# A change to a kernel

A Trainium2 kernel in raw Bass. Each change is traced through the code before it is run; then its result is given, and at the end why.

## The kernel

This version passes the check below. Parts that the changes do not touch are left out, as marked.

~~~python
from contextlib import ExitStack
import concourse.bass as bass
from concourse import mybir
F32 = mybir.dt.float32
BF16 = mybir.dt.bfloat16
FP16 = mybir.dt.float16
FP8 = mybir.dt.float8e4
ACT = mybir.ActivationFunctionType
ALU = mybir.AluOpType
AX = mybir.AxisListType
MASKED = -1e30
def wait(eng, sem, value, passed=None):
# ... lines 13 to 17 left out
def apart(eng, passed):
    eng.sem_inc(passed, 1)
def clear(nc, sems):
    ids = sorted(s.num for s in sems)
    first = 0
# ... lines 23 to 26 left out
def cross_attention(nc, x_in, x_out, ctx_t, mask_rows, k_scratch, q_scratch, row_template, identity, w_q, w_k, w_v, w_o, tag):
    B, S2 = 32, ctx_t.shape[2]
    C = ctx_t.shape[1]
    Q, D, H = 100, 128, 16
    HD = D // H
    HP = H // 2
    KT = -(-S2 // 128)
    KREM = S2 - (KT - 1) * 128
    NQ = 4
    SCALE = HD ** -0.5
    HALF = S2 // 2
    PIECE = HALF // 2
    KCH = 482
    NCH = 3
    LAG = 1
    STEPS = NQ * KT
# ... lines 43 to 45 left out
    with ExitStack() as ctx:
        sems = []
        def sb(name, shape, dt=F32):
            return ctx.enter_context(nc.sbuf_tensor(f"{tag}_{name}", shape, dt))
        def pb(name, shape):
            return ctx.enter_context(nc.psum_tensor(f"{tag}_{name}", shape, F32))
        def sem(name):
            sems.append(ctx.enter_context(nc.semaphore(f"{tag}_{name}")))
            return sems[-1]
        ident = sb("ident", [128, 128])
# ... lines 56 to 69 left out
        x_res = sb("x_res", [Q, D])
# ... lines 71 to 83 left out
        resid = sb("resid", [Q, D])
# ... lines 85 to 89 left out
        x_new = sb("x_new", [Q, D])
# ... lines 91 to 100 left out
        x_res_in = sem("x_res_in")
# ... lines 102 to 106 left out
        out_stored = sem("out_stored")
# ... lines 108 to 125 left out
        x_new_ready = sem("x_new_ready")
# ... lines 127 to 134 left out
            def __init__(self, i, k):
                self.static = isinstance(i, int)
                self.i, self.k = i, k
                self.n = k if self.static else i * 2 + k
                def alive(o):
                    return not self.static or 0 <= k + o < B
                self.A, self.L, self.B, self.C, self.D = alive(3), alive(2), alive(1), alive(0), alive(-1)
                if self.static:
                    self.uses = U_A * clamp(k + 3) + U_B * clamp(k + 1) + U_C * clamp(k) + U_D * clamp(k - 1)
                else:
                    self.uses = i * (2 * (U_A + U_B + U_C + U_D)) + (U_A * (k + 3) + U_B * (k + 1) + U_C * k + U_D * (k - 1))
                u = []
                if self.D:
                    u += [("turn_back", 0, 1)]
                if self.C:
                    u += [("max_rows1", 0, 4)]
                if self.D:
                    u += [("att_t", 0, 7)]
                if self.A:
                    u += [("x_t", 0, 9)]
                if self.D:
                    u += [("proj_o", 0, 12)]
                if self.A:
                    u += [("q", 0, 16)] + [("k", c, 19 + 3 * c) for c in range(NCH)]
                if self.B:
                    u += [("v", 0, 28), ("v", 1, 31), ("max_rows0", 0, 34), ("v", 2, 38)]
                self.todo = u
# ... lines 162 to 185 left out
        passed = {e: sem(f"{e}_passed") for e in ("sp", "pe", "dve", "pool")}
# ... lines 187 to 356 left out
        def _(act):
            def take_misc(st, name, c):
# ... lines 359 to 372 left out
                else:
# ... lines 374 to 378 left out
                    if whole < 4:
                        ins = nc.scalar.copy(v_op[0:KREM, par, KT - 1, :, 0:HD],
# ... lines 381 to 383 left out
            def body(st):
                todo = list(st.todo)
                for s in range(STEPS + 2):
# ... lines 387 to 392 left out
                    if st.C and s < STEPS:
# ... lines 394 to 396 left out
                        nc.scalar.activation(probs[0:m, s % NP, :], s_bank[s % 2][0:m, 0:4 * Q], ACT.Exp,
                                             scale=SCALE).then_inc(exp_done, 1)
# ... lines 399 to 403 left out
        def _(dve):
# ... lines 405 to 420 left out
            def body(st):
                for s in range(STEPS):
                    if st.B:
                        for p in pieces_at(s):
                            h, half = divmod(p, 2)
# ... lines 426 to 463 left out
        def _(pool):
            pool.wait_ge(weights_in, 16 * 6)
            nc.gpsimd.memset(expo[:, :], -0.5).then_inc(const_set, 1)
            for par in range(2):
                ins = nc.gpsimd.tensor_copy(q_max[:, par, :, :], tmpl[:, :].unsqueeze(2).to_broadcast([128, H, Q]))
# ... lines 469 to 503 left out
class BankUses:
    def __init__(self, names, banks, full, taken, first=0):
        self.order = {name: n for n, name in enumerate(names)}
        self.banks, self.first = banks, first
        self.per = [len(range(b, len(names), banks)) for b in range(banks)]
        self.full_sem, self.taken_sem = full, taken
    def bank(self, name):
        return self.first + self.order[name] % self.banks
    def count(self, i, name, plus):
        per, before = self.per[self.order[name] % self.banks], self.order[name] // self.banks
        return i * per + (before + plus)
    def wait_free(self, eng, i, name):
        eng.wait_ge(self.taken_sem[self.bank(name) - self.first], self.count(i, name, 1))
    def fill(self, ins, name):
        ins.then_inc(self.full_sem[self.bank(name) - self.first], 1)
    def wait_full(self, eng, i, name):
        eng.wait_ge(self.full_sem[self.bank(name) - self.first], self.count(i, name, 1))
    def take(self, ins, name):
        ins.then_inc(self.taken_sem[self.bank(name) - self.first], 1)
    def wait_taken(self, eng, i, name):
        eng.wait_ge(self.taken_sem[self.bank(name) - self.first], self.count(i, name, 2))
def free_at_first(eng, sems):
    for s in sems:
        eng.sem_inc(s, 1)
class LayerNorm:
    def __init__(self, sb, sem, tag, rows, groups, eps, passed):
        self.rows, self.G, self.eps, self.passed = rows, groups, eps, passed
        self.stats = sb(f"{tag}_stats", [rows, groups, 6])
        self.mv = sb(f"{tag}_mv", [rows, groups, 2])
        self.var = sb(f"{tag}_var", [rows, groups])
        self.rstd = sb(f"{tag}_rstd", [rows, groups])
        self.stats_ready = sem(f"{tag}_stats_ready")
        self.mean_var_ready = sem(f"{tag}_mean_var_ready")
        self.var_ready = sem(f"{tag}_var_ready")
        self.rstd_ready = sem(f"{tag}_rstd_ready")
# ... lines 539 to 554 left out
def self_attention0(nc, x_in, x_out, identity, identity_bf, causal, head_rows, w_qkv, b_qk, b_v, w_o, b_o, tag):
    B, Q, D = x_in.shape
    H = 16
    HD = D // H
    G = 4
    SCALE = HD ** -0.5
    NQ = 4
    with ExitStack() as ctx:
        sems = []
        def sb(name, shape, dt=F32):
            return ctx.enter_context(nc.sbuf_tensor(f"{tag}_{name}", shape, dt))
        def sem(name):
            sems.append(ctx.enter_context(nc.semaphore(f"{tag}_{name}")))
            return sems[-1]
        ident = sb("ident", [128, 128])
        ident_bf = sb("ident_bf", [Q, Q], BF16)
        mask = sb("mask", [Q, NQ, Q], BF16)
        rows = sb("rows", [128, H])
# ... lines 573 to 579 left out
        x_res = sb("x_res", [Q, G, D])
# ... lines 581 to 594 left out
        resid = sb("resid", [Q, G, D])
        x_new = sb("x_new", [Q, G, D])
        bank = [ctx.enter_context(nc.psum_tensor(f"{tag}_bank{n}", [128, 512], F32)) for n in range(8)]
        const_in = sem("const_in")
        const_set = sem("const_set")
        x_in_s = sem("x_in")
        x_res_in = sem("x_res_in")
# ... lines 602 to 607 left out
        x_new_ready = sem("x_new_ready")
        out_stored = sem("out_stored")
# ... lines 610 to 612 left out
        uses_a = ring("a", [("x_t", j) for j in range(G)] + [("qkv", j) for j in range(G)], 2, 0)
# ... lines 614 to 617 left out
        passed = {e: sem(f"{e}_passed") for e in ("sp", "pe", "act", "dve")}
        ln = LayerNorm(sb, sem, "ln", Q, G, 1e-5, passed["dve"])
        N = B // G
        ctx.callback(clear, nc, sems)
        block = ctx.enter_context(nc.Block())
        def group(dram, i):
            return dram.rearrange("b q d -> q b d")[:, bass.ds(i * G, G), :]
        @block.sync
        def _(sp):
# ... lines 627 to 644 left out
        def _(pe):
            pe.wait_ge(const_in, 16 * N_CONST)
            pe.wait_ge(const_set, 10)
            def turn_x(i):
                pe.wait_ge(x_in_s, i * 16 + 16)
                for j in range(G):
                    uses_a.wait_free(pe, i, ("x_t", j))
                    b = bank[uses_a.bank(("x_t", j))]
                    uses_a.fill(pe.transpose(b[:, 0:Q], x[:, j, :], ident[0:Q, 0:Q]), ("x_t", j))
            def project(i):
                for j in range(G):
                    uses_a.wait_taken(pe, i, ("x_t", j))
                    uses_a.wait_free(pe, i, ("qkv", j))
# ... lines 658 to 708 left out
            def project_out(i):
                for j in range(G):
                    name = ("y", j)
                    uses_b.wait_taken(pe, i, ("att_t", j))
                    uses_b.wait_free(pe, i, name)
                    uses_b.fill(pe.matmul(bank[uses_b.bank(name)][0:Q, 0:D], att_t[:, j, :], wo[:, :], start=True,
                                          stop=True), name)
# ... lines 716 to 738 left out
        def _(act):
            def copy(i, uses, dst, name, src):
                uses.wait_full(act, i, name)
                uses.take(nc.scalar.copy(dst, src(bank[uses.bank(name)])), name)
# ... lines 743 to 745 left out
            def exponentials(i, j):
                for g in range(NQ):
                    uses_s.wait_taken(act, i, ("s", j, g))
                    nc.scalar.activation(probs[:, j, 4 * g:4 * g + 4, :], probs[:, j, 4 * g:4 * g + 4, :], ACT.Exp,
                                         scale=SCALE).then_inc(exp_done, 1)
# ... lines 751 to 761 left out
            def load(i):
                act.dma_start(x[:, :, :], group(x_in, i)).then_inc(x_in_s, 16)
# ... lines 764 to 782 left out
        def _(dve):
            free_at_first(dve, uses_a.taken_sem + uses_s.taken_sem + uses_b.taken_sem + [out_stored, bias_added, k_blocks_ready])
# ... lines 785 to 788 left out
            dve.wait_ge(const_in, 16 * N_CONST)
            dve.wait_ge(const_set, 10)
            def add_biases(i):
                for j in range(G):
                    name = ("qkv", j)
                    uses_a.wait_full(dve, i, name)
                    b = bank[uses_a.bank(name)]
                    nc.vector.tensor_scalar(q_t[:, j, :], b[:, 0:Q], bqk[:, 0:1], None, ALU.add)
                    dve.wait_ge(k_blocks_ready, i * G + 1)
                    nc.vector.tensor_scalar(k_t[:, j, :], b[:, 128:128 + Q], bqk[:, 1:2], None, ALU.add)
                    uses_a.take(nc.vector.tensor_tensor(v_new[:, j, :], b[0:Q, 256:384], bv[:, :], ALU.add), name)
            def place_v(i):
                uses_a.wait_taken(dve, i, ("qkv", G - 1))
                nc.vector.tensor_copy(v_op[:, :, :, 0:HD],
                                      v_new[:, :, :].rearrange("q j (h d) -> q j h d", d=HD)).then_inc(v_placed, 1)
            def less_maximum(i, j):
                for g in range(NQ):
# ... lines 806 to 809 left out
                    nc.vector.tensor_reduce(neg[:, j, hs], s, AX.X, ALU.max, negate=True).then_inc(max_ready, 1)
                    dve.wait_ge(max_ready, i * (G * NQ) + (NQ * j + g + 1))
                    uses_s.take(nc.vector.tensor_tensor(probs[:, j, hs, :], s,
                                                        neg[:, j, hs].unsqueeze(2).to_broadcast([Q, NQ, Q]),
                                                        ALU.add), name)
            def divide(i):
                for j in range(G):
# ... lines 817 to 819 left out
                    nc.vector.reciprocal(rden[:, j, :], heads[:, :, HD]).then_inc(rden_ready, 1)
                    dve.wait_ge(rden_ready, i * G + (j + 1))
                    uses_b.take(nc.vector.tensor_tensor(att[:, j, :].rearrange("q (h d) -> q h d", d=HD),
                                                        heads[:, :, 0:HD],
                                                        rden[:, j, :].unsqueeze(2).to_broadcast([Q, H, HD]), ALU.mult),
                                name)
            def add_bias_o(i):
                dve.wait_ge(x_res_in, i * 16 + 16)
                for j in range(G):
                    nc.vector.tensor_tensor(res0[:, j, :], x_res[:, j, :], bo[:, :], ALU.add).then_inc(bias_added, 1)
            def add_residual(i):
                for j in range(G):
                    name = ("y", j)
                    dve.wait_ge(bias_added, i * G + (j + 2))
                    uses_b.wait_full(dve, i, name)
                    uses_b.take(nc.vector.tensor_tensor(resid[:, j, :], bank[uses_b.bank(name)][0:Q, 0:D],
                                                        res0[:, j, :], ALU.add), name)
                    uses_b.wait_taken(dve, i, name)
                    ln.statistics(nc, dve, i, j, resid[:, j, :])
            def normalise(i):
                dve.wait_ge(out_stored, i * 16 + 1)
                for j in range(G):
                    ln.apply(nc, dve, i, j, x_new[:, j, :], resid[:, j, :]).then_inc(x_new_ready, 1)
            add_biases(0)
            place_v(0)
            for j in range(G):
                less_maximum(0, j)
            with dve.Fori(0, N - 1) as i:
                add_biases(i + 1)
                add_bias_o(i)
                less_maximum(i + 1, 0)
                uses_b.wait_full(dve, i, ("o", G - 1))
                place_v(i + 1)
                divide(i)
                less_maximum(i + 1, 1)
                less_maximum(i + 1, 2)
                add_residual(i)
                less_maximum(i + 1, 3)
                normalise(i)
            add_bias_o(N - 1)
            divide(N - 1)
            add_residual(N - 1)
            normalise(N - 1)
        @block.gpsimd
        def _(pool):
            pool.wait_ge(const_in, 16 * N_CONST)
            pool.wait_ge(const_set, 10)
            def blocks(i):
                for j in range(G):
                    uses_a.wait_taken(pool, i, ("qkv", j))
                    nc.gpsimd.tensor_tensor(k_blocks[:, j, :, :], k_t[:, j, :].unsqueeze(1).to_broadcast([D, H, Q]),
                                            rows[:, :].unsqueeze(2).to_broadcast([D, H, Q]),
                                            ALU.mult).then_inc(k_blocks_ready, 1)
            def powers(i):
                for j in range(G):
                    ln.power(nc, pool, i, j, expo)
            blocks(0)
            with pool.Fori(0, N - 1) as i:
                blocks(i + 1)
# ... lines 879 to 942 stand in the diff
    G = 5
    N = T // (128 * G)
    assert N * 128 * G == T
    CH = [(f0, min(128, F - f0)) for f0 in range(0, F, 128)]
    NC = len(CH)
    with ExitStack() as ctx:
        sems = []
        def sb(name, shape, dt=F32):
            return ctx.enter_context(nc.sbuf_tensor(f"{tag}_{name}", shape, dt))
        def sem(name):
            sems.append(ctx.enter_context(nc.semaphore(f"{tag}_{name}")))
            return sems[-1]
# ... lines 955 to 966 stand in the diff
        h = sb("h", [128, G, F])
        hq = sb("hq", [128, G, F])
# ... lines 969 to 1062 stand in the diff
            m = F - 128 * full
# ... lines 1064 to 1133 stand in the diff
            with pool.Fori(0, N) as i:
                for j in range(G):
                    ln.power(nc, pool, i, j, expo)
def ffn_fp8(nc, x_in, x_out, identity, w1_t, b1, w2_t, b2, tag):
    T, D = x_in.shape
    F = w1_t.shape[1]
    NC = F // 128
    G = 5
    N = T // (128 * G)
    assert N * 128 * G == T
    with ExitStack() as ctx:
        sems = []
        def sb(name, shape, dt=F32):
            return ctx.enter_context(nc.sbuf_tensor(f"{tag}_{name}", shape, dt))
        def sem(name):
            sems.append(ctx.enter_context(nc.semaphore(f"{tag}_{name}")))
            return sems[-1]
        ident = sb("ident", [128, 128])
        expo = sb("expo", [128, 1])
        w1 = sb("w1", [D, F])
        b1s = sb("b1s", [128, NC])
        w2 = sb("w2", [128, NC, D])
        w2q = sb("w2q", [128, NC, D], FP8)
        b2s = sb("b2s", [128, D])
        b2q = sb("b2q", [128, D], FP16)
        x = sb("x", [128, G, D])
        x_t = sb("x_t", [D, G, 128])
        hq = sb("hq", [128, G, NC, 128], FP8)
        y = sb("y", [128, G, D], FP16)
        resid = sb("resid", [128, G, D])
        x_new = sb("x_new", [128, G, D])
        bank = [ctx.enter_context(nc.psum_tensor(f"{tag}_bank{n}", [128, 512], F32)) for n in range(5)]
        const_in = sem("const_in")
        const_set = sem("const_set")
        x_in_s = [sem(f"x_in{j}") for j in range(G)]
        resid_ready = sem("resid_ready")
        x_new_ready = sem("x_new_ready")
        out_stored = [sem(f"out_stored{j}") for j in range(G)]
        names = [(name, j) for name in ("x_t", "h", "y") for j in range(G)]
        uses = BankUses(names, 5, [sem(f"full{n}") for n in range(5)], [sem(f"taken{n}") for n in range(5)])
        passed = {e: sem(f"{e}_passed") for e in ("sp", "pe", "act", "dve")}
        ln = LayerNorm(sb, sem, "ln", 128, G, 1e-5, passed["dve"])
        x_tiles = x_in.rearrange("(n p) d -> n p d", p=128)
        out_tiles = x_out.rearrange("(n p) d -> n p d", p=128)
        ctx.callback(clear, nc, sems)
        block = ctx.enter_context(nc.Block())
        @block.sync
        def _(sp):
            for dst, src in ((ident[:, :], identity), (w1[:, :], w1_t), (b1s[:, :], b1),
                             (w2[:, :, :], w2_t.rearrange("(c p) d -> p c d", p=128)),
                             (b2s[:, :], b2.partition_broadcast(128))):
                sp.dma_start(dst, src).then_inc(const_in, 16)
            with sp.Fori(0, N) as i:
                for j in range(G):
                    sp.wait_ge(resid_ready, i * G + 1)
                    apart(sp, passed["sp"])
                    sp.dma_start(x[:, j, :], x_tiles[i * G + j]).then_inc(x_in_s[j], 16)
                for j in range(G):
                    sp.wait_ge(x_new_ready, i * G + (j + 1))
                    apart(sp, passed["sp"])
                    sp.dma_start(out_tiles[i * G + j], x_new[:, j, :]).then_inc(out_stored[j], 16)
            for j in range(G):
                sp.wait_ge(out_stored[j], 16 * N + 1)
        @block.tensor
        def _(pe):
            pe.wait_ge(const_in, 16 * 5)
            pe.wait_ge(const_set, 3)
            with pe.Fori(0, N) as i:
                for j in range(G):
                    name = ("x_t", j)
                    pe.wait_ge(x_in_s[j], i * 16 + 16)
                    uses.wait_free(pe, i, name)
                    uses.fill(pe.transpose(bank[uses.bank(name)][:, 0:128], x[:, j, :], ident[:, :]), name)
                for j in range(G):
# ... lines 1208 to 1210 left out
                    for c in range(NC):
                        last = pe.matmul(bank[uses.bank(name)][:, 128 * c:128 * (c + 1)], w1[:, 128 * c:128 * (c + 1)],
                                         x_t[:, j, :], start=True, stop=True)
                    uses.fill(last, name)
                for j in range(G):
# ... lines 1216 to 1218 left out
                    apart(pe, passed["pe"])
                    for c in range(NC):
                        last = pe.matmul(bank[uses.bank(name)][:, 0:D], hq[:, j, c, :], w2q[:, c, :], start=(c == 0),
                                         stop=(c == NC - 1))
                    uses.fill(last, name)
        @block.scalar
        def _(act):
            act.wait_ge(const_in, 16 * 5)
            with act.Fori(0, N) as i:
# ... lines 1228 to 1240 left out
        def _(dve):
            free_at_first(dve, uses.taken_sem + out_stored + [resid_ready])
            nc.vector.memset(expo[:, :], -0.5).then_inc(const_set, 1)
            dve.wait_ge(const_in, 16 * 5)
# ... lines 1245 to 1247 left out
            with dve.Fori(0, N) as i:
                for j in range(G):
# ... lines 1250 to 1254 left out
                    nc.vector.tensor_tensor(resid[:, j, :], y[:, j, :], x[:, j, :], ALU.add).then_inc(resid_ready, 1)
                    dve.wait_ge(resid_ready, i * G + (j + 2))
                    ln.statistics(nc, dve, i, j, resid[:, j, :])
                for j in range(G):
                    dve.wait_ge(out_stored[j], i * 16 + 1)
                    ln.apply(nc, dve, i, j, x_new[:, j, :], resid[:, j, :]).then_inc(x_new_ready, 1)
        @block.gpsimd
        def _(pool):
# ... lines 1263 to 1266 left out
def self_attention1(nc, x_in, x_out, identity, identity_bf, causal, ln_scale, ln_bias, w_qkv, w_o, tag):
    S, P, D = x_in.shape
    H = 16
    HD = w_o.shape[0] // H
    G = 5
    PT = 128 // S
    N = P // (PT * G)
    SCALE = HD ** -0.5
    CH = H * HD // 128
    assert N * G * PT == P and S == 32 and HD == 64
    with ExitStack() as ctx:
        sems = []
        def sb(name, shape, dt=F32):
            return ctx.enter_context(nc.sbuf_tensor(f"{tag}_{name}", shape, dt))
        def sem(name):
            sems.append(ctx.enter_context(nc.semaphore(f"{tag}_{name}")))
            return sems[-1]
        ident = sb("ident", [128, 128])
# ... lines 1285 to 1292 left out
        x_res = sb("x_res", [128, G, D])
        xn = sb("xn", [128, G, D])
# ... lines 1295 to 1300 left out
        inv = sb("inv", [128, G, H])
# ... lines 1302 to 1304 left out
        resid = sb("resid", [128, G, D])
        x_new = sb("x_new", [128, G, D])
        bank = [ctx.enter_context(nc.psum_tensor(f"{tag}_bank{n}", [128, 512], F32)) for n in range(8)]
        const_in = sem("const_in")
        const_set = sem("const_set")
        x_in_s = sem("x_in")
        x_res_in = sem("x_res_in")
# ... lines 1312 to 1318 left out
        added = sem("added")
        x_new_ready = sem("x_new_ready")
        out_stored = sem("out_stored")
# ... lines 1322 to 1326 left out
        uses_a = BankUses(front, 4, [sem(f"full_a{n}") for n in range(4)], [sem(f"taken_a{n}") for n in range(4)])
        uses_b = BankUses(back, 4, [sem(f"full_b{n}") for n in range(4)], [sem(f"taken_b{n}") for n in range(4)], 4)
        N_CONST = 7
        passed = {e: sem(f"{e}_passed") for e in ("sp", "pe", "act", "dve")}
        ln_a = LayerNorm(sb, sem, "ln_a", 128, G, 1e-6, passed["dve"])
        ln = LayerNorm(sb, sem, "ln", 128, G, 1e-5, passed["dve"])
        ctx.callback(clear, nc, sems)
        block = ctx.enter_context(nc.Block())
        @block.sync
        def _(sp):
            for dst, src in ((ident[:, :], identity), (ident_bf[:, :], identity_bf), (mask[:, :, :], causal),
                             (lns[:, :], ln_scale), (lnb[:, :], ln_bias), (wqkv[:, :], w_qkv),
                             (wo[:, :, :], w_o.rearrange("(c p) d -> p c d", p=128))):
                sp.dma_start(dst, src).then_inc(const_in, 16)
            def rows(dram, i, p):
                return dram.rearrange("s (n p) d -> p s n d", p=PT)[p, :, bass.ds(i * G, G), :]
            def load(i):
                sp.wait_ge(xn_ready, i * G + 1)
                apart(sp, passed["sp"])
                for p in range(PT):
                    sp.dma_start(x[S * p:S * (p + 1), :, :], rows(x_in, i, p)).then_inc(x_in_s, 16)
            def load_res(i):
                sp.wait_ge(added, i * G + 1)
                apart(sp, passed["sp"])
                for p in range(PT):
                    sp.dma_start(x_res[S * p:S * (p + 1), :, :], rows(x_in, i, p)).then_inc(x_res_in, 16)
            def store(i):
                sp.wait_ge(x_new_ready, i * G + G)
# ... lines 1355 to 1366 left out
        def _(pe):
# ... lines 1368 to 1422 left out
            def project_out(i, j):
                name = ("y", j)
                for c in range(2):
                    uses_b.wait_taken(pe, i, ("att", j, c))
                uses_b.wait_free(pe, i, name)
                for c in range(CH):
                    last = pe.matmul(bank[uses_b.bank(name)][:, 0:D], att_t[:, j, c, :], wo[:, c, :], start=(c == 0),
                                     stop=(c == CH - 1))
                uses_b.fill(last, name)
# ... lines 1432 to 1452 left out
        def _(act):
            act.wait_ge(const_in, 16 * N_CONST)
            def copy(i, uses, dst, name):
                uses.wait_full(act, i, name)
                b = bank[uses.bank(name)][:, :]
                if len(dst.shape) == 3:
                    b = b.rearrange("p (c n) -> p c n", c=4)
                uses.take(nc.scalar.copy(dst, b), name)
# ... lines 1461 to 1490 left out
        def _(dve):
# ... lines 1492 to 1569 left out
        def _(pool):
# ... lines 1571 to 1580 left out
def mask_row_values(nc, mask, mask_rows):
    B, S2 = mask.shape
    with ExitStack() as ctx:
# ... lines 1584 to 1592 left out
        def _(sp):
# ... lines 1594 to 1598 left out
        def _(dve):
# ... lines 1600 to 1602 left out
    B, Q, D = a["x"].shape
    S2 = a["ctx_t"].shape[2]
    def scratch(name, shape, dt=F32):
        return nc.dram_tensor(name, shape, dt, kind="Internal").ap()
# ... lines 1607 to 1623 left out
def laid_out(x, ctx_768, mask_BxS2_bf1, L0_attn_W_qkv, L0_attn_b_qkv, L0_attn_W_o, L0_attn_b_o, L0_xattn_Wq, L0_xattn_Wk,
# ... lines 1625 to 1628 left out
    Q, D = x.shape[1:]
    S = x.shape[0]
    H = 16
    HD = D // H
# ... lines 1633 to 1687 left out
~~~

## The check

Each version is built for the chip and then run in the instruction-level simulator with its race detector on. The run must end, and the outputs must be finite and agree with the reference within bounds. A version can fail by a data race, a semaphore race, a deadlock, NaN or inf, wrong values, a read of memory that it has not written, or a refusal by the build. The simulator fills memory that was never written with NaN and refuses most reads of bytes that still belong to an earlier tile.

## Change 1, to the kernel above

~~~diff
--- before.py
+++ after.py
@@ -879,64 +879,78 @@
                 powers(i)
             powers(N - 1)
 class Fp4:
-    STEPS = 13
-    def __init__(self, sb, sem, tag, width, groups, step=None):
-        self.W, self.NB, self.G = width, width // 16, groups
-        self.step, self.before, self.per = (sem(f"{tag}_step"), 0, groups * self.STEPS) if step is None else step
-        self.top = sb(f"{tag}_top", [128, groups, self.NB])
-        self.scale = sb(f"{tag}_scale", [128, groups, self.NB])
-        self.inv = sb(f"{tag}_inv", [128, groups, self.NB])
-        self.half = sb(f"{tag}_half", [128, groups, self.NB])
-        self.xn = sb(f"{tag}_xn", [128, groups, width])
-        self.mag = sb(f"{tag}_mag", [128, groups, width])
-        self.sign = sb(f"{tag}_sign", [128, groups, width])
-        self.low = sb(f"{tag}_low", [128, groups, width])
-        self.high = sb(f"{tag}_high", [128, groups, width])
+    SCALE_STEPS, STEPS = 4, 13
+    def __init__(self, sb, sem, tag, width, spans):
+        self.W, self.NB, self.spans = width, width // 16, spans
+        tiles = max(b for _, b, _ in spans)
+        self.step = sem(f"{tag}_step")
+        self.top = sb(f"{tag}_top", [128, tiles, self.NB])
+        self.scale = sb(f"{tag}_scale", [128, tiles, self.NB])
+        self.inv = sb(f"{tag}_inv", [128, tiles, self.NB])
+        self.half = sb(f"{tag}_half", [128, tiles, self.NB])
+        self.xn = sb(f"{tag}_xn", [128, tiles, width])
+        self.mag = sb(f"{tag}_mag", [128, tiles, width])
+        self.sign = sb(f"{tag}_sign", [128, tiles, width])
+        self.low = sb(f"{tag}_low", [128, tiles, width])
+        self.high = sb(f"{tag}_high", [128, tiles, width])
         self.scaled = sem(f"{tag}_scaled")
         self.magnitudes = sem(f"{tag}_magnitudes")
-    def blocks(self, ap, rows):
-        return ap.rearrange("p (n e) -> p n e", e=16)
-    def wide(self, t, j, rows):
-        return t[0:rows, j, :].unsqueeze(2).to_broadcast([rows, self.NB, 16])
-    def scale_down(self, nc, dve, i, j, x, rows):
-        at = [self.before + j * self.STEPS]
-        def then(ins):
-            at[0] = at[0] + 1
-            ins.then_inc(self.step, 1)
-            dve.wait_ge(self.step, i * self.per + at[0])
-        then(nc.vector.tensor_reduce(self.top[0:rows, j, :], self.blocks(x, rows), AX.X, ALU.max,
-                                     apply_absolute_value=True))
-        then(nc.vector.tensor_scalar(self.scale[0:rows, j, :], self.top[0:rows, j, :], 1.0 / 6.0, 1e-12, ALU.mult,
-                                     ALU.max))
-        then(nc.vector.reciprocal(self.inv[0:rows, j, :], self.scale[0:rows, j, :]))
-        then(nc.vector.tensor_scalar(self.half[0:rows, j, :], self.scale[0:rows, j, :], 0.5, None, ALU.mult))
-        nc.vector.tensor_tensor(self.blocks(self.xn[0:rows, j, :], rows), self.blocks(x, rows),
-                                self.wide(self.inv, j, rows), ALU.mult).then_inc(self.scaled, 1)
-    def split_sign(self, nc, act, i, j, rows):
-        act.wait_ge(self.scaled, i * self.G + (j + 1))
-        nc.scalar.activation(self.sign[0:rows, j, :], self.xn[0:rows, j, :], ACT.Sign)
-        nc.scalar.activation(self.mag[0:rows, j, :], self.xn[0:rows, j, :], ACT.Abs).then_inc(self.magnitudes, 1)
-    def quantise(self, nc, dve, i, j, out, rows):
-        dve.wait_ge(self.magnitudes, i * self.G + (j + 1))
-        at = [self.before + j * self.STEPS + 4]
-        mag, low, high = (t[0:rows, j, :] for t in (self.mag, self.low, self.high))
-        def then(ins):
-            at[0] = at[0] + 1
-            ins.then_inc(self.step, 1)
-            dve.wait_ge(self.step, i * self.per + at[0])
-        def above(out, mid, acc):
-            then(nc.vector.scalar_tensor_tensor(out=out, in0=mag, scalar=mid, in1=acc, op0=ALU.is_gt, op1=ALU.add))
-        then(nc.vector.tensor_scalar(high, mag, 5.0, 2.0, ALU.is_gt, ALU.mult))
-        above(high, 3.5, high)
-        above(high, 2.5, high)
-        then(nc.vector.tensor_scalar(low, mag, 0.25, None, ALU.is_gt))
-        then(nc.vector.scalar_tensor_tensor(out=low, in0=high, scalar=2.0, in1=low, op0=ALU.mult, op1=ALU.add))
-        above(low, 0.75, low)
-        above(low, 1.25, low)
-        above(low, 1.75, low)
-        then(nc.vector.tensor_tensor(low, low, self.sign[0:rows, j, :], ALU.mult))
-        return nc.vector.tensor_tensor(self.blocks(out, rows), self.blocks(low, rows), self.wide(self.half, j, rows),
-                                       ALU.mult)
+    def of(self, t, span):
+        j0, j1, rows = span
+        return t[0:rows, j0:j1, :].rearrange("p j w -> p (j w)")
+    def blocks(self, t, span):
+        j0, j1, rows = span
+        return t[0:rows, j0:j1, :].rearrange("p j (n e) -> p (j n) e", e=16)
+    def wide(self, t, span):
+        return self.of(t, span).unsqueeze(2).to_broadcast([span[2], (span[1] - span[0]) * self.NB, 16])
+    def run_steps(self, dve, i, first, steps):
+        P = len(self.spans)
+        for k, step in enumerate(steps):
+            for p, span in enumerate(self.spans):
+                if k > 0:
+                    dve.wait_ge(self.step, i * (P * self.STEPS) + (P * (first + k - 1) + p + 1))
+                step(span).then_inc(self.step, 1)
+    def scale_down(self, nc, dve, i, x):
+        P, v = len(self.spans), nc.vector
+        self.run_steps(dve, i, 0, [
+            lambda s: v.tensor_reduce(self.of(self.top, s), self.blocks(x, s), AX.X, ALU.max, apply_absolute_value=True),
+            lambda s: v.tensor_scalar(self.of(self.scale, s), self.of(self.top, s), 1.0 / 6.0, 1e-12, ALU.mult, ALU.max),
+            lambda s: v.reciprocal(self.of(self.inv, s), self.of(self.scale, s)),
+            lambda s: v.tensor_scalar(self.of(self.half, s), self.of(self.scale, s), 0.5, None, ALU.mult)])
+        for p, span in enumerate(self.spans):
+            dve.wait_ge(self.step, i * (P * self.STEPS) + (P * (self.SCALE_STEPS - 1) + p + 1))
+            v.tensor_tensor(self.blocks(self.xn, span), self.blocks(x, span), self.wide(self.inv, span),
+                            ALU.mult).then_inc(self.scaled, 1)
+    def split_sign(self, nc, act, i):
+        for p, span in enumerate(self.spans):
+            act.wait_ge(self.scaled, i * len(self.spans) + (p + 1))
+            nc.scalar.activation(self.of(self.sign, span), self.of(self.xn, span), ACT.Sign)
+            nc.scalar.activation(self.of(self.mag, span), self.of(self.xn, span), ACT.Abs).then_inc(self.magnitudes, 1)
+    def quantise(self, nc, dve, i, out, done):
+        P, v = len(self.spans), nc.vector
+        for p in range(P):
+            dve.wait_ge(self.magnitudes, i * P + (p + 1))
+        def above(name, mid):
+            def step(s):
+                acc = self.of(name, s)
+                return v.scalar_tensor_tensor(out=acc, in0=self.of(self.mag, s), scalar=mid, in1=acc, op0=ALU.is_gt,
+                                              op1=ALU.add)
+            return step
+        self.run_steps(dve, i, self.SCALE_STEPS, [
+            lambda s: v.tensor_scalar(self.of(self.high, s), self.of(self.mag, s), 5.0, 2.0, ALU.is_gt, ALU.mult),
+            above(self.high, 3.5),
+            above(self.high, 2.5),
+            lambda s: v.tensor_scalar(self.of(self.low, s), self.of(self.mag, s), 0.25, None, ALU.is_gt),
+            lambda s: v.scalar_tensor_tensor(out=self.of(self.low, s), in0=self.of(self.high, s), scalar=2.0,
+                                             in1=self.of(self.low, s), op0=ALU.mult, op1=ALU.add),
+            above(self.low, 0.75),
+            above(self.low, 1.25),
+            above(self.low, 1.75),
+            lambda s: v.tensor_tensor(self.of(self.low, s), self.of(self.low, s), self.of(self.sign, s), ALU.mult)])
+        for p, span in enumerate(self.spans):
+            dve.wait_ge(self.step, i * (P * self.STEPS) + (P * (self.STEPS - 1) + p + 1))
+            v.tensor_tensor(self.blocks(out, span), self.blocks(self.low, span), self.wide(self.half, span),
+                            ALU.mult).then_inc(done, 1)
 def ffn_fp4(nc, x_in, x_out, identity, w_gate, w_up, w_down, tag):
     T, D = x_in.shape
     F = w_gate.shape[0]
@@ -955,12 +969,13 @@
         ident = sb("ident", [128, 128])
         expo = sb("expo", [128, 1])
         w_rows = sb("w_rows", [128, 2 * NC, D])
-        wd_rows = sb("wd_rows", [D, F])
+        wd_rows = sb("wd_rows", [D, 1, F])
         w_quant = sb("w_quant", [128, 2 * NC, D])
-        wd_quant = sb("wd_quant", [D, F])
+        wd_quant = sb("wd_quant", [D, 1, F])
         wg_t = sb("wg_t", [D, 2, F])
         wd_t = sb("wd_t", [128, NC, D])
         x = sb("x", [128, G, D])
+        x_res = sb("x_res", [128, G, D])
         xq = sb("xq", [128, G, D])
         xq_t = sb("xq_t", [D, G, 128])
         sig = sb("sig", [128, G, F])
@@ -969,94 +984,115 @@
         hq_t = sb("hq_t", [128, G, NC, 128])
         resid = sb("resid", [128, G, D])
         x_new = sb("x_new", [128, G, D])
-        bank = [ctx.enter_context(nc.psum_tensor(f"{tag}_bank{n}", [128, 512], F32)) for n in range(5)]
-        w_bank = [ctx.enter_context(nc.psum_tensor(f"{tag}_w_bank{n}", [128, 512], F32)) for n in range(3)]
+        bank = [ctx.enter_context(nc.psum_tensor(f"{tag}_bank{n}", [128, 512], F32)) for n in range(8)]
+        w_bank = bank[5:8]
         const_in = sem("const_in")
         const_set = sem("const_set")
         w_quantised = sem("w_quantised")
         w_turned = sem("w_turned")
         w_ready = sem("w_ready")
-        x_in_s = [sem(f"x_in{j}") for j in range(G)]
+        x_in_s = sem("x_in")
+        x_res_in = sem("x_res_in")
         xq_ready = sem("xq_ready")
         sig_ready = sem("sig_ready")
-        gated = sem("gated")
+        added = sem("added")
         hq_ready = sem("hq_ready")
         x_new_ready = sem("x_new_ready")
-        out_stored = [sem(f"out_stored{j}") for j in range(G)]
-        names = [(name, j) for name in ("xq_t", "gate", "up", "hq_t", "y") for j in range(G)]
-        uses = BankUses(names, 5, [sem(f"full{n}") for n in range(5)], [sem(f"taken{n}") for n in range(5)])
+        out_stored = sem("out_stored")
+        uses_a = BankUses([(name, j) for name in ("hq_t", "y", "xq_t") for j in range(G)], 4,
+                          [sem(f"full_a{n}") for n in range(4)], [sem(f"taken_a{n}") for n in range(4)])
+        uses_g = BankUses([(name, j) for j in range(G) for name in ("gate", "up")], 4,
+                          [sem(f"full_g{n}") for n in range(4)], [sem(f"taken_g{n}") for n in range(4)], 4)
         N_CONST = 2 + 2 * NC
         passed = {e: sem(f"{e}_passed") for e in ("sp", "pe", "act", "dve")}
         ln = LayerNorm(sb, sem, "ln", 128, G, 1e-5, passed["dve"])
-        qw = Fp4(sb, sem, "qw", D, 2 * NC)
-        qd = Fp4(sb, sem, "qd", F, 1)
-        q_step = sem("q_step")
-        qx = Fp4(sb, sem, "qx", D, G, (q_step, 0, 2 * G * Fp4.STEPS))
-        qh = Fp4(sb, sem, "qh", F, G, (q_step, G * Fp4.STEPS, 2 * G * Fp4.STEPS))
-        x_tiles = x_in.rearrange("(n p) d -> n p d", p=128)
-        out_tiles = x_out.rearrange("(n p) d -> n p d", p=128)
+        qw = Fp4(sb, sem, "qw", D, [(2 * c, 2 * c + 2, m) for c, (f0, m) in enumerate(CH)])
+        qd = Fp4(sb, sem, "qd", F, [(0, 1, D)])
+        spans = [(0, 3, 128), (3, G, 128)]
+        P = len(spans)
+        qx = Fp4(sb, sem, "qx", D, spans)
+        qh = Fp4(sb, sem, "qh", F, spans)
+        def span_of(j):
+            return [p for p, (j0, j1, _) in enumerate(spans) if j0 <= j < j1][0]
+        def group(dram, i):
+            return dram.rearrange("(n p) d -> p n d", p=128)[:, bass.ds(i * G, G), :]
         ctx.callback(clear, nc, sems)
         block = ctx.enter_context(nc.Block())
         @block.sync
         def _(sp):
             for n, w in enumerate((w_gate, w_up)):
                 for c, (f0, m) in enumerate(CH):
-                    sp.dma_start(w_rows[0:m, NC * n + c, :], w[f0:f0 + m, :]).then_inc(const_in, 16)
-            sp.dma_start(wd_rows[:, :], w_down).then_inc(const_in, 16)
+                    sp.dma_start(w_rows[0:m, 2 * c + n, :], w[f0:f0 + m, :]).then_inc(const_in, 16)
+            sp.dma_start(wd_rows[:, 0, :], w_down).then_inc(const_in, 16)
             sp.dma_start(ident[:, :], identity).then_inc(const_in, 16)
-            with sp.Fori(0, N) as i:
-                for j in range(G):
-                    sp.wait_ge(x_new_ready, i * G + 1)
+            def load(i):
+                if not isinstance(i, int) or i > 0:
+                    sp.wait_ge(qx.scaled, i * P)
                     apart(sp, passed["sp"])
-                    sp.dma_start(x[:, j, :], x_tiles[i * G + j]).then_inc(x_in_s[j], 16)
-                for j in range(G):
-                    sp.wait_ge(x_new_ready, i * G + (j + 2))
-                    apart(sp, passed["sp"])
-                    sp.dma_start(out_tiles[i * G + j], x_new[:, j, :]).then_inc(out_stored[j], 16)
-            for j in range(G):
-                sp.wait_ge(out_stored[j], 16 * N + 1)
+                sp.dma_start(x[:, :, :], group(x_in, i)).then_inc(x_in_s, 16)
+            def load_res_and_store(i):
+                sp.wait_ge(added, i * G + 1)
+                apart(sp, passed["sp"])
+                sp.dma_start(x_res[:, :, :], group(x_in, i)).then_inc(x_res_in, 16)
+                sp.wait_ge(x_new_ready, i * G + G)
+                apart(sp, passed["sp"])
+                sp.dma_start(group(x_out, i), x_new[:, :, :]).then_inc(out_stored, 16)
+            load(0)
+            load(1)
+            with sp.Fori(0, N - 2) as i:
+                load(i + 2)
+                load_res_and_store(i)
+            load_res_and_store(N - 2)
+            load_res_and_store(N - 1)
+            sp.wait_ge(out_stored, 16 * N + 1)
         @block.tensor
         def _(pe):
             pe.wait_ge(const_in, 16 * N_CONST)
             for n in range(2):
                 for c, (f0, m) in enumerate(CH):
-                    pe.wait_ge(w_quantised, NC * n + c + 1)
-                    last = pe.transpose(w_bank[n][:, f0:f0 + m], w_quant[0:m, NC * n + c, :], ident[0:m, 0:m])
+                    pe.wait_ge(w_quantised, c + 1)
+                    last = pe.transpose(w_bank[n][:, f0:f0 + m], w_quant[0:m, 2 * c + n, :], ident[0:m, 0:m])
                 last.then_inc(w_turned, 1)
-            pe.wait_ge(w_quantised, 2 * NC + 1)
+            pe.wait_ge(w_quantised, NC + 1)
             for c, (f0, m) in enumerate(CH):
-                last = pe.transpose(w_bank[2][0:m, 128 * c:128 * (c + 1)], wd_quant[:, f0:f0 + m], ident[:, :])
+                last = pe.transpose(w_bank[2][0:m, 128 * c:128 * (c + 1)], wd_quant[:, 0, f0:f0 + m], ident[:, :])
             last.then_inc(w_turned, 1)
             pe.wait_ge(w_ready, 3)
-            with pe.Fori(0, N) as i:
+            def project_in(i):
                 for j in range(G):
                     name = ("xq_t", j)
-                    pe.wait_ge(xq_ready, i * G + (j + 1))
-                    uses.wait_free(pe, i, name)
-                    uses.fill(pe.transpose(bank[uses.bank(name)][:, 0:128], xq[:, j, :], ident[:, :]), name)
-                for n, kind in enumerate(("gate", "up")):
-                    for j in range(G):
+                    pe.wait_ge(xq_ready, i * P + (span_of(j) + 1))
+                    uses_a.wait_free(pe, i, name)
+                    uses_a.fill(pe.transpose(bank[uses_a.bank(name)][:, 0:128], xq[:, j, :], ident[:, :]), name)
+                for j in range(G):
+                    uses_a.wait_taken(pe, i, ("xq_t", j))
+                    for n, kind in enumerate(("gate", "up")):
                         name = (kind, j)
-                        uses.wait_taken(pe, i, ("xq_t", j))
-                        uses.wait_free(pe, i, name)
-                        uses.fill(pe.matmul(bank[uses.bank(name)][:, 0:F], xq_t[:, j, :], wg_t[:, n, :], start=True,
-                                            stop=True), name)
+                        uses_g.wait_free(pe, i, name)
+                        uses_g.fill(pe.matmul(bank[uses_g.bank(name)][:, 0:F], xq_t[:, j, :], wg_t[:, n, :], start=True,
+                                              stop=True), name)
+            def project_out(i):
                 for j in range(G):
                     name = ("hq_t", j)
-                    pe.wait_ge(hq_ready, i * G + (j + 1))
-                    uses.wait_free(pe, i, name)
+                    pe.wait_ge(hq_ready, i * P + (span_of(j) + 1))
+                    uses_a.wait_free(pe, i, name)
                     for c, (f0, m) in enumerate(CH):
-                        last = pe.transpose(bank[uses.bank(name)][0:m, 128 * c:128 * (c + 1)], hq[:, j, f0:f0 + m],
+                        last = pe.transpose(bank[uses_a.bank(name)][0:m, 128 * c:128 * (c + 1)], hq[:, j, f0:f0 + m],
                                             ident[:, :])
-                    uses.fill(last, name)
+                    uses_a.fill(last, name)
                 for j in range(G):
                     name = ("y", j)
-                    uses.wait_taken(pe, i, ("hq_t", j))
-                    uses.wait_free(pe, i, name)
+                    uses_a.wait_taken(pe, i, ("hq_t", j))
+                    uses_a.wait_free(pe, i, name)
                     for c, (f0, m) in enumerate(CH):
-                        last = pe.matmul(bank[uses.bank(name)][:, 0:D], hq_t[0:m, j, c, :], wd_t[0:m, c, :],
+                        last = pe.matmul(bank[uses_a.bank(name)][:, 0:D], hq_t[0:m, j, c, :], wd_t[0:m, c, :],
                                          start=(c == 0), stop=(c == NC - 1))
-                    uses.fill(last, name)
+                    uses_a.fill(last, name)
+            project_in(0)
+            with pe.Fori(0, N - 1) as i:
+                project_out(i)
+                project_in(i + 1)
+            project_out(N - 1)
         def copy_chunks(dst, src):
             full = F // 128
             nc.scalar.copy(dst[:, 0:full, :], src[:, 0:128 * full].rearrange("p (c n) -> p c n", c=full))
@@ -1064,70 +1100,102 @@
             return nc.scalar.copy(dst[0:m, full, :], src[0:m, 128 * full:128 * (full + 1)])
         @block.scalar
         def _(act):
-            for c in range(2 * NC):
-                qw.split_sign(nc, act, 0, c, CH[c % NC][1])
-            qd.split_sign(nc, act, 0, 0, D)
+            qw.split_sign(nc, act, 0)
+            qd.split_sign(nc, act, 0)
             for n in range(2):
                 act.wait_ge(w_turned, n + 1)
                 nc.scalar.copy(wg_t[:, n, :], w_bank[n][:, 0:F]).then_inc(w_ready, 1)
             act.wait_ge(w_turned, 3)
             copy_chunks(wd_t, w_bank[2]).then_inc(w_ready, 1)
-            with act.Fori(0, N) as i:
-                for j in range(G):
-                    qx.split_sign(nc, act, i, j, 128)
+            def take_hq_t(i):
+                for j in range(G):
+                    name = ("hq_t", j)
+                    uses_a.wait_full(act, i, name)
+                    uses_a.take(copy_chunks(hq_t[:, j, :, :], bank[uses_a.bank(name)]), name)
+            def take_xq_t(i):
                 for j in range(G):
                     name = ("xq_t", j)
-                    uses.wait_full(act, i, name)
-                    uses.take(nc.scalar.copy(xq_t[:, j, :], bank[uses.bank(name)][:, 0:128]), name)
+                    uses_a.wait_full(act, i, name)
+                    uses_a.take(nc.scalar.copy(xq_t[:, j, :], bank[uses_a.bank(name)][:, 0:128]), name)
+            def sigmoids(i):
                 for j in range(G):
                     name = ("gate", j)
-                    uses.wait_full(act, i, name)
-                    nc.scalar.activation(sig[:, j, :], bank[uses.bank(name)][:, 0:F], ACT.Sigmoid).then_inc(sig_ready, 1)
-                for j in range(G):
-                    qh.split_sign(nc, act, i, j, 128)
-                for j in range(G):
-                    name = ("hq_t", j)
-                    uses.wait_full(act, i, name)
-                    uses.take(copy_chunks(hq_t[:, j, :, :], bank[uses.bank(name)]), name)
+                    uses_g.wait_full(act, i, name)
+                    nc.scalar.activation(sig[:, j, :], bank[uses_g.bank(name)][:, 0:F],
+                                         ACT.Sigmoid).then_inc(sig_ready, 1)
+            qx.split_sign(nc, act, 0)
+            take_xq_t(0)
+            qx.split_sign(nc, act, 1)
+            sigmoids(0)
+            qh.split_sign(nc, act, 0)
+            with act.Fori(0, N - 2) as i:
+                qx.split_sign(nc, act, i + 2)
+                take_hq_t(i)
+                take_xq_t(i + 1)
+                sigmoids(i + 1)
+                qh.split_sign(nc, act, i + 1)
+            take_hq_t(N - 2)
+            take_xq_t(N - 1)
+            sigmoids(N - 1)
+            qh.split_sign(nc, act, N - 1)
+            take_hq_t(N - 1)
         @block.vector
         def _(dve):
-            free_at_first(dve, uses.taken_sem + out_stored + [x_new_ready])
+            free_at_first(dve, uses_a.taken_sem + uses_g.taken_sem + [out_stored, added])
             nc.vector.memset(expo[:, :], -0.5).then_inc(const_set, 1)
             dve.wait_ge(const_in, 16 * N_CONST)
-            for c in range(2 * NC):
-                m = CH[c % NC][1]
-                qw.scale_down(nc, dve, 0, c, w_rows[0:m, c, :], m)
-                qw.quantise(nc, dve, 0, c, w_quant[0:m, c, :], m).then_inc(w_quantised, 1)
-            qd.scale_down(nc, dve, 0, 0, wd_rows[:, :], D)
-            qd.quantise(nc, dve, 0, 0, wd_quant[:, :], D).then_inc(w_quantised, 1)
-            with dve.Fori(0, N) as i:
-                for j in range(G):
-                    dve.wait_ge(x_in_s[j], i * 16 + 16)
-                    qx.scale_down(nc, dve, i, j, x[:, j, :], 128)
-                    qx.quantise(nc, dve, i, j, xq[:, j, :], 128).then_inc(xq_ready, 1)
-                for j in range(G):
-                    gate, up = ("gate", j), ("up", j)
+            qw.scale_down(nc, dve, 0, w_rows)
+            qw.quantise(nc, dve, 0, w_quant, w_quantised)
+            qd.scale_down(nc, dve, 0, wd_rows)
+            qd.quantise(nc, dve, 0, wd_quant, w_quantised)
+            def quantise_x(i):
+                dve.wait_ge(x_in_s, i * 16 + 16)
+                qx.scale_down(nc, dve, i, x)
+                if not isinstance(i, int) or i > 0:
+                    uses_a.wait_taken(dve, i - 1, ("xq_t", G - 1))
+                qx.quantise(nc, dve, i, xq, xq_ready)
+            def gate_and_quantise(i):
+                for j in range(G):
+                    name = ("gate", j)
                     dve.wait_ge(sig_ready, i * G + (j + 1))
-                    uses.take(nc.vector.tensor_tensor(h[:, j, :], bank[uses.bank(gate)][:, 0:F], sig[:, j, :], ALU.mult),
-                              gate)
-                for j in range(G):
-                    gate, up = ("gate", j), ("up", j)
-                    uses.wait_full(dve, i, up)
-                    uses.wait_taken(dve, i, gate)
-                    uses.take(nc.vector.tensor_tensor(h[:, j, :], bank[uses.bank(up)][:, 0:F], h[:, j, :], ALU.mult), up)
-                    uses.wait_taken(dve, i, up)
-                    qh.scale_down(nc, dve, i, j, h[:, j, :], 128)
-                    qh.quantise(nc, dve, i, j, hq[:, j, :], 128).then_inc(hq_ready, 1)
+                    uses_g.take(nc.vector.tensor_tensor(h[:, j, :], bank[uses_g.bank(name)][:, 0:F], sig[:, j, :],
+                                                        ALU.mult), name)
+                    if j > 0:
+                        times_up(i, j - 1)
+                times_up(i, G - 1)
+                for j in range(G):
+                    uses_g.wait_taken(dve, i, ("up", j))
+                qh.scale_down(nc, dve, i, h)
+                qh.quantise(nc, dve, i, hq, hq_ready)
+            def times_up(i, j):
+                name = ("up", j)
+                uses_g.wait_full(dve, i, name)
+                uses_g.wait_taken(dve, i, ("gate", j))
+                uses_g.take(nc.vector.tensor_tensor(h[:, j, :], bank[uses_g.bank(name)][:, 0:F], h[:, j, :], ALU.mult),
+                            name)
+            def add_and_normalise(i):
+                dve.wait_ge(x_res_in, i * 16 + 16)
                 for j in range(G):
                     name = ("y", j)
-                    uses.wait_full(dve, i, name)
-                    uses.take(nc.vector.tensor_tensor(resid[:, j, :], bank[uses.bank(name)][:, 0:D], x[:, j, :],
-                                                      ALU.add), name)
-                    uses.wait_taken(dve, i, name)
+                    uses_a.wait_full(dve, i, name)
+                    uses_a.take(nc.vector.tensor_tensor(resid[:, j, :], bank[uses_a.bank(name)][:, 0:D], x_res[:, j, :],
+                                                        ALU.add), name)
+                    uses_a.wait_taken(dve, i, name)
+                    dve.sem_inc(added, 1)
                     ln.statistics(nc, dve, i, j, resid[:, j, :])
-                for j in range(G):
-                    dve.wait_ge(out_stored[j], i * 16 + 1)
+                dve.wait_ge(out_stored, i * 16 + 1)
+                for j in range(G):
                     ln.apply(nc, dve, i, j, x_new[:, j, :], resid[:, j, :]).then_inc(x_new_ready, 1)
+            quantise_x(0)
+            quantise_x(1)
+            gate_and_quantise(0)
+            with dve.Fori(0, N - 2) as i:
+                quantise_x(i + 2)
+                add_and_normalise(i)
+                gate_and_quantise(i + 1)
+            add_and_normalise(N - 2)
+            gate_and_quantise(N - 1)
+            add_and_normalise(N - 1)
         @block.gpsimd
         def _(pool):
             pool.wait_ge(const_set, 1)
~~~

### Trace

1. Hunks in order.
 - `Fp4`: per-tile methods become per-span ones. Touches `top`, `scale`, `inv`, `half`, `xn`, `mag`, `sign`, `low`, `high`, and the semaphores `step`, `scaled`, `magnitudes`.
 - Allocations: `wd_rows` and `wd_quant` become `[D, 1, F]`, and `x_res [128, G, D]` is new.
 - PSUM: `bank` has 8 tensors and `w_bank = bank[5:8]` aliases them.
 - Semaphores: `x_in_s` and `out_stored` are single; `x_res_in` and `added` are new; `gated` goes.
 - Bank rings: `uses_a` has banks 0-3 and names `hq_t, y, xq_t`; `uses_g` has banks 4-7 with gate/up alternating.
 - SP: `load` and `load_res_and_store`, software pipelined.
 - PE: `project_in(0)`, then a loop of `project_out(i)` and `project_in(i + 1)`, then the tail.
 - ACT: `take_hq_t`, `take_xq_t`, `sigmoids`, pipelined.
 - DVE: `quantise_x`, `gate_and_quantise`, `add_and_normalise`, pipelined; `free_at_first` covers both taken lists, `out_stored` and `added`.

2. `Fp4` counts, with P = 2. In `scale_down`, step k waits `2*(k-1)+p+1`, which is the same span's previous step. The final multiply waits `2*3+p+1`, so `inv` and `half` are complete. In `quantise`, `first` = 4; k = 1 waits `2*4+p+1`, i.e. 9 or 10, and k = 8 waits 23 or 24. The last product waits `2*12+p+1` = 25 or 26. Thirteen steps times two spans is 26 per group, equal to `P * self.STEPS`. The counts close. The first quantise step has no `step` wait, but it follows waits on both `magnitudes` increments, which follow `scaled`.

3. Does ACT overwrite `sign` or `mag` while DVE still reads them? ACT waits `scaled` for the next group. DVE reaches that increment only after issuing the old `quantise`, and each old step up to the last read of `sign` was waited on by its successor (25, 26). This closes. `xn` is rewritten after `magnitudes` of the previous group; ScalarE is strict FIFO per the Trainium skill's TensorE page (queue depths), and `Abs` stands behind `Sign`.

4. Weights. `w_rows` index `2 * c + n` matches span `(2c, 2c+2, m)`, whose rows 0:m are exactly those loaded. `w_quantised` gets one increment per span, NC in all, plus one from `qd`; PE waits `c + 1` and `NC + 1`. `w_bank` is read by ACT before `w_ready` reaches 3, and PE waits for that before `project_in`. The aliasing of banks 5-7 closes. Eight banks of 2 KiB fill PSUM exactly; the old code also held 5 + 3.

5. SP. `load(0)` has no wait and `x` is fresh. `load(1)` waits `qx.scaled >= 2`, after group 0's two final reads of `x`. That also requires `x_in_s >= 16`, so two loads are never in flight on one semaphore. `load_res_and_store(0)` waits `added >= 1`, met by the initial increment. For i = 1 it waits 6 = 1 + 5 increments of `added`, each issued after `uses_a.wait_taken` on that read of `x_res`. Those close. T is not printed within the function, so N cannot be stated from it.

6. The `uses_g` ring. Order is gate0, up0, gate1, up1, ..., gate4, up4, with indices 0 to 9 over 4 banks: gate0 in bank 4, up0 in 5, gate1 in 6, up1 in 7, gate2 again in 4 with `before` = 1. PE fills in that same order, starting with gate0 at i = 0, and gate0 waits `taken >= 0 + 0 + 1`, which is 1 from `free_at_first`. This ring starts consistently.

7. The `uses_a` ring. The order numbers are hq_t 0-4, y 5-9, xq_t 10-14. `self.per` is 4, 4, 4, 3. The first user of the ring on PE is `project_in(0)`, whose first name is `("xq_t", 0)`: number 10, bank 10 % 4 = 2, `before` = 10 // 4 = 2.
 Its lines are `uses_a.wait_free(pe, i, name)`, then the transpose. `wait_free` waits `self.count(i, name, 1)`, which is `0 * 4 + (2 + 1)` = 3 on `taken_a2`.

8. Question: what value does `taken_a2` have then? `free_at_first` does `eng.sem_inc(s, 1)` once per semaphore, giving 1. Further increments come only from `uses_a.take` on names in bank 2: hq_t 2 (number 2), y 1 (number 6), xq_t 0 (10) and xq_t 4 (14).
 - hq_t and y are filled in `project_out(0)`, issued by PE after `project_in(0)`.
 - ACT's `take_hq_t(0)` stands after `take_xq_t(0)`, which first waits `full_a2 >= 3`.
 - DVE's y take is in `add_and_normalise(0)` and waits `full` of y.
 None can run before PE passes xq_t 0. The value stays at 1 against a wait of 3.

9. Could the list be meant for a shifted index, with xq_t of group i+1 counted as the third phase of group i? Then `project_in` would have to pass i - 1 for the count, with some starting credit. The code passes `i` unshifted in `project_in(0)`, `take_xq_t(0)` and in `uses_a.wait_taken(dve, i - 1, ("xq_t", G - 1))`. The actual order xq_t(0), hq_t(0), y(0), xq_t(1), ... is that of a ring beginning with `xq_t`, and the printed tuple has it last. There is no other increment of `taken_a` in the printed diff.

10. Consequence for the others. ACT, after `qx.split_sign(nc, act, 0)`, stops at `full_a2 >= 3` with value 0. DVE runs `quantise_x(0)`. In `quantise_x(1)` it completes `scale_down` and then waits for xq_t 4 of group 0: number 14, bank 2, `before` 3, `taken_a2 >= 5`. SP has issued `load(1)` and waits in `load(2)` for `scaled >= 4`. That is reached, so SP goes on to `load_res_and_store(0)`: `x_res` loads, and it then waits `x_new_ready >= 5`. Every engine is parked.

11. Could something fail earlier? Accesses before the stall are the weight phase (step 4), `quantise_x(0)` and the scaling half of group 1. `xq` rows 0:128 of all five tiles are written by spans (0,3) and (3,5) before `xq_ready`. `x_res` loads into memory with no prior user in this function. Operands are SBUF fp32, legal for VectorE. `x_res` adds 5 * 128 * 4 = 2560 bytes per partition; the full SBUF total cannot be formed from what is printed. No uninitialised read appears.

12. Weighing. The forecast rests on step 8: the first `wait_free` on the `uses_a` ring asks for 3 where only 1 can ever arrive, on every schedule. No race or refusal was found ahead of it. The kernel is expected to hang when PE reaches `("xq_t", 0)` of group 0.

Verdict before the run: it deadlocks (chance of passing: 3 in 100).

### Result

The version deadlocked.

~~~text
DeadlockException: Deadlock detected!
simulate(): machine quiescent with 20 timeline(s) still parked — deadlock:
  core 0 I-10232: parked on SemWait { wait: SyncWait { sync_type: semaphore, id: 219, ant_name: Some("ff0_ln_var_ready"), wait_mode: sem_ge_reg, wait_value: None, wait_reg: Some("Pool_tmp_10229") }, receive_overhead_ns: 35 }
  core 0 I-8786: parked on SemWait { wait: SyncWait { sync_type: semaphore, id: 195, ant_name: Some("ff0_x_new_ready"), wait_mode: sem_ge_reg, wait_value: None, wait_reg: Some("SP_tmp_8783") }, receive_overhead_ns: 0 }
  core 0 I-8825: parked on SemWait { wait: SyncWait { sync_type: semaphore, id: 203, ant_name: Some("ff0_taken_a2"), wait_mode: sem_ge_imm, wait_value: Some(3), wait_reg: None }, receive_overhead_ns: 29 }
  core 0 I-9084: parked on SemWait { wait: SyncWait { sync_type: semaphore, id: 199, ant_name: Some("ff0_full_a2"), wait_mode: sem_ge_imm, wait_value: Some(3), wait_reg: None }, receive_overhead_ns: 8 }
[cut]
~~~

## Trying a fix

Step 8 found it: I-8825 asks 3 of ff0_taken_a2; I-9084 asks 3 of ff0_full_a2. The names must start with xq_t. Behind it, quantise_x(i + 2) awaits xq_t of group i + 1, behind y 4; y 4 needs y 0 taken, later on DVE. Scaling alone must come first.

~~~diff
--- before.py
+++ after.py
@@ -1000,5 +1000,5 @@
         x_new_ready = sem("x_new_ready")
         out_stored = sem("out_stored")
-        uses_a = BankUses([(name, j) for name in ("hq_t", "y", "xq_t") for j in range(G)], 4,
+        uses_a = BankUses([(name, j) for name in ("xq_t", "hq_t", "y") for j in range(G)], 4,
                           [sem(f"full_a{n}") for n in range(4)], [sem(f"taken_a{n}") for n in range(4)])
         uses_g = BankUses([(name, j) for j in range(G) for name in ("gate", "up")], 4,
@@ -1149,7 +1149,8 @@
             qd.scale_down(nc, dve, 0, wd_rows)
             qd.quantise(nc, dve, 0, wd_quant, w_quantised)
-            def quantise_x(i):
+            def scale_x(i):
                 dve.wait_ge(x_in_s, i * 16 + 16)
                 qx.scale_down(nc, dve, i, x)
+            def quantise_x(i):
                 if not isinstance(i, int) or i > 0:
                     uses_a.wait_taken(dve, i - 1, ("xq_t", G - 1))
@@ -1187,10 +1188,13 @@
                 for j in range(G):
                     ln.apply(nc, dve, i, j, x_new[:, j, :], resid[:, j, :]).then_inc(x_new_ready, 1)
+            scale_x(0)
             quantise_x(0)
+            scale_x(1)
             quantise_x(1)
             gate_and_quantise(0)
             with dve.Fori(0, N - 2) as i:
+                scale_x(i + 2)
+                add_and_normalise(i)
                 quantise_x(i + 2)
-                add_and_normalise(i)
                 gate_and_quantise(i + 1)
             add_and_normalise(N - 2)
~~~

With xq_t numbered 0 to 4, its first wait asks 1, and PE's fills follow the ring. Early scaling releases ACT's split_sign, so hq_t and y proceed; add_and_normalise frees the y banks before quantise_x awaits xq_t 4. No memory is added, and the Fp4 counts stay. The remaining risk is a fault in code that never ran, such as a race in the new pipeline or in left-out LayerNorm lines; the printed waits close. Chance of passing: 82 in 100.

The patched version passed the check.

The run confirms that the two edits together clear the hang; the patched version was not run on a chip. The patch cures the fault, but neither edit was tested alone, so the second cycle rests on the code. "Must" is too strong twice: a separate ring for `xq_t` would also serve, and PE could issue those transposes before `project_out(i)`, if ACT's takes and the ring's counts were put in the same order. It gives up quantising group i + 2 ahead of `add_and_normalise(i)`.

## Why change 1 failed

`BankUses.count` gives a name's place in its bank as `self.order[name] // self.banks`, so the names that share a bank must stand in the list in the order in which the engines use them, prologue included. Before the change one loop used one ring in its listed order, `xq_t`, `gate`, `up`, `hq_t`, `y`, and DVE waited for nothing from a later group.

The second cycle, which no run showed by itself, has another rule: an engine may not wait for a fill that PE issues behind a bank which that same engine frees only later.

A chip would hang too: the Trainium skill's page on debugging hangs names unsatisfiable semaphore waits as a cause.

The trace in hindsight. The forecast was right. Step 8 decided it, on step 7's count, and step 10's account of SP fits I-8786 on `ff0_x_new_ready`. The trace stops at the first cycle and misses the one among `quantise_x(2)`, `project_out(0)` and `add_and_normalise(0)`, which the patched version breaks by moving `quantise_x(i + 2)` behind `add_and_normalise(i)`. Step 5 leaves N open, since T is not printed; the finding does not depend on it. The wait value of 3 bears out step 9's reading that the index is not shifted.

To carry over. When a change pipelines a loop over a shared ring of banks, compare the ring's list of names with the order in which the engine first uses them, prologue included, and compute the first wait against the initial credit. Then check that no consumer waits for a later group's fill that the producer issues behind a bank which this consumer frees only after that wait.
